# A change to a kernel

A Trainium2 kernel in raw Bass for eight cores. Each change is traced through the code before it is run; then its result is given, and at the end why.

## The inputs

The reference program's inputs, by name, type and shape, before any split over the cores:

~~~text
x: float32 [16, 512, 512]
ctx_1024: float32 [16, 512, 512]
g_xattn: float32 [1]
g_ffn: float32 [1]
L0_ffn_w1: float32 [2048, 512]
L0_ffn_b1: float32 [2048]
L0_ffn_w2: float32 [512, 2048]
L0_ffn_b2: float32 [512]
~~~

## The kernel

This version passes the check below. Parts that the changes do not touch are left out, as marked.

~~~python
from contextlib import ExitStack
import numpy as np
import concourse.bass as bass
from concourse import mybir
ALU = mybir.AluOpType
ACT = mybir.ActivationFunctionType
F32 = mybir.dt.float32
BF16 = mybir.dt.bfloat16
F16 = mybir.dt.float16
F8 = mybir.dt.float8e4
CORES = 8
P = 128
HEADS = 16
LOCAL = 128
NEG = -1e9
EPS = 1e-5
BLK = 4
DC = 4
GRP = 4
GROUPS = HEADS // GRP
PAIRS = HEADS // 2
HALF = 2
BIG = 3.0e38
ROWS = 3 * (512 // HEADS)
QUERIES = 3
K_DIRECT, Q_DIRECT = 2, 1
PROBS = 3
PE_SUMS = 12
W1_STAGES = 4
W2_PIECES = 16
EXP_LAG = 2
NMAX_LAG = GRP
NMAXT_LAG = GRP + 2
ST_LAG = 8
EXPT_LAG = ST_LAG + 1
SELECT_LAG = EXPT_LAG + GRP - 1
PV_LAG = ST_LAG + 8
ONES_LAG = PV_LAG + 1
PICK_AT = HEADS - GRP + ONES_LAG + 2
SPARE = 3 * P
MAXIMA = slice(512 - P // 2, 512)
LAST_PV = HEADS - GRP + PV_LAG
OUT_COPY_AT = LAST_PV + 1
OUT_AT = LAST_PV + 3
ATTN_AT = OUT_AT
X1_AT = ATTN_AT + 1
STATS2_AT = X1_AT + 1
NORM2_AT = STATS2_AT + 2
XT_AT = NORM2_AT + 1
QT_AT = -20
STATS1_AT, NORM1_AT, Q_HI_AT, Q_LO_AT = QT_AT - 7, QT_AT - 5, QT_AT - 4, QT_AT - 2
KT_AT = -24
K_HI_AT, K_LO_AT = KT_AT - 6, KT_AT - 5
Q_LATER = {1: 11, 2: 8}
FFN_AT = HEADS * (HALF - 1) + XT_AT + 2
FFN1_RATE, FFN2_RATE = 8, 4
WARM_UP = 24
FILLED = range(4, 40)
W1_AT, W1_STEP = 8, 4
W2_AT, W2_STEP = FFN_AT - 4, 2
BULK_AT, BULK_STEP = 16, 8
def window(qb):
    lo, hi = max(0, qb - 1), min(BLK - 1, qb + 1)
    return lo, hi - lo + 1, (lo - qb + 1) * P
def key_due(t, at, blocks):
    return [n for n in range(K_DIRECT, blocks) if t == at + HEADS * n]
def query_due(t, at, blocks):
    return [n for n in range(Q_DIRECT, blocks) if t == at + HEADS * n + Q_LATER.get(n, 0)]
def head(t, lag, blocks):
    s = t - lag
    return [(s // HEADS, s % HEADS, s)] if 0 <= s < HEADS * blocks else []
def unit(t, lag, blocks):
    return [(n, h // GRP, s // GRP) for n, h, s in head(t, lag, blocks) if h % GRP == 0]
def flamingo_block(nc, x, ctx_in, g_xattn, g_ffn, w1t, b1t, w2t, b2, picks, out):
    NB, N, D = x.shape
    FT = w1t.shape[0]
    F = FT * P
    DH = D // HEADS
    SCALE = float(DH) ** -0.5
    BLOCKS = NB * BLK
    HALVES = BLOCKS // HALF
    FFN1_SLOTS = FT * 3 * DC // FFN1_RATE
    FFN2_SLOTS = FT // FFN2_RATE
    FFN_SLOTS = FFN1_SLOTS + HALF * FFN2_SLOTS
    assert N == BLK * P and D == DC * P and F == FT * P and FFN_SLOTS == HALF * HEADS
    def due(t, at):
        return [n for n in range(BLOCKS) if t == HEADS * n + at]
    def ffn1_done_at(s, f):
        return FFN_AT + FFN_SLOTS * s + (3 * DC * (f + 1) - 1) // FFN1_RATE
    def ffn2_done_at(n):
        return FFN_AT + FFN_SLOTS * (n // HALF) + FFN1_SLOTS + FFN2_SLOTS * (n % HALF + 1) - 1
    def sums_on_pe(u):
        return u < PE_SUMS
    def ones_due(t):
        return [u for n, g, u in unit(t, ONES_LAG, BLOCKS) if sums_on_pe(u)]
    def picks_due(t):
        return [n for n in range(BLOCKS) if t == HEADS * n + PICK_AT and sums_on_pe(GROUPS * n)]
    def maxima_due(t, beside_transposed):
        return [(n, g, u) for n, g, u in unit(t, NMAXT_LAG, BLOCKS) if sums_on_pe(u) == beside_transposed]
    T_TILES = [t for t in range(FFN_AT + FFN_SLOTS * HALVES)
               if head(t, ST_LAG, BLOCKS) or ones_due(t) or maxima_due(t, True)]
    S_TILES = [t for t in range(FFN_AT + FFN_SLOTS * HALVES)
               if head(t, 0, BLOCKS) or picks_due(t) or maxima_due(t, False)]
    CLOCK = range(0, FFN_AT + FFN_SLOTS * HALVES + 4)
    with ExitStack() as stack:
        def sb(name, shape, dt):
            return stack.enter_context(nc.sbuf_tensor(name, shape, dt))
        def bank(name):
            return stack.enter_context(nc.psum_tensor(name, [P, 512], F32))
        def sem(name):
            return stack.enter_context(nc.semaphore(name))
        ctx_sb = [sb(f"ctx_sb{b}", [P, BLK, D], F32) for b in range(NB)]
        x1 = [sb(f"x1_{b}", [P, BLK, D], F32) for b in range(NB)]
        norm1 = sb("norm1", [P, D], F32)
        norm2 = sb("norm2", [P, 2, D], F32)
        q_split = sb("q_split", [P, 2, HEADS, 2, DH], F16)
        k_split = sb("k_split", [P, 2, HEADS, 2, DH], F16)
        queries = sb("queries", [P, QUERIES, HEADS, P], F16)
        keys = sb("keys", [P, BLK, HEADS, P], F16)
        packed_k = sb("packed_k", [P, PAIRS, P], F16)
        packed_q = sb("packed_q", [P, PAIRS, P], F16)
        w1_hi = sb("w1_hi", [P, DC, F], F16)
        w1_lo = sb("w1_lo", [P, DC, F], BF16)
        w2_q = sb("w2_q", [P, FT, D], F8)
        xt_hi = sb("xt_hi", [P, DC, 2, HALF, P], F16)
        xt_lo = sb("xt_lo", [P, DC, 2, HALF, P], F16)
        hq = sb("hq", [P, FT, 2, HALF * P], F8)
        masked = sb("masked", [P, 3, 3 * P], F32)
        probs_t = sb("probs_t", [P, PROBS, GRP, 3 * P], F32)
        nmax = sb("nmax", [P, 2, P], F16)
        out_t = sb("out_t", [P, GROUPS * P], F32)
        sums_t = sb("sums_t", [P, GROUPS * P], F32)
        attn = sb("attn", [P, D], F32)
        y16 = sb("y16", [P, HALF, D], F16)
        y = sb("y", [P, HALF, D], F32)
        mask = sb("mask", [P, 3 * P], F32)
        ident = sb("ident", [P, P], F32)
        ident16 = sb("ident16", [P, P], F16)
        ones = sb("ones", [P, DH], F32)
        b1_sb = sb("b1_sb", [P, FT], F32)
        b2_q = sb("b2_q", [P, D], F16)
        gates = sb("gates", [P, 2], F32)
        tg = sb("tg", [P, 2], F32)
        nbias = sb("nbias", [P, BLOCKS * HEADS], F32)
        sums = sb("sums", [P, BLOCKS, HEADS], F32)
        rsum = sb("rsum", [P, HEADS], F32)
        stats1 = sb("stats1", [P, BLOCKS, 6], F32)
        aggr1 = sb("aggr1", [P, BLOCKS, 2], F32)
# ... lines 149 to 158 left out
        o_bank = bank("o_bank")
        m_bank = bank("m_bank")
# ... lines 161 to 173 left out
        k_hi_done, k_lo_done = sem("k_hi_done"), sem("k_lo_done")
        qT_done, q_even, q_odd = sem("qT_done"), sem("q_even"), sem("q_odd")
        kT_done, k_even, k_odd = sem("kT_done"), sem("k_even"), sem("k_odd")
        k_lo_first, kT_first, k_rows_first = sem("k_lo_first"), sem("kT_first"), sem("k_rows_first")
        q_hi_first, q_lo_first, qT_first = sem("q_hi_first"), sem("q_lo_first"), sem("qT_first")
        q_rows_first = sem("q_rows_first")
        k_even_first, k_odd_first = sem("k_even_first"), sem("k_odd_first")
        q_even_first, q_odd_first = sem("q_even_first"), sem("q_odd_first")
        q_packed, k_packed = sem("q_packed"), sem("k_packed")
        q_rows = [sem(f"q_rows{i}") for i in range(QUERIES)]
        k_rows = [sem(f"k_rows{i}") for i in range(BLK)]
        scores_done, max_done, exp_done = sem("scores_done"), sem("max_done"), sem("exp_done")
        nmax_hi_done, nmax_done, sums_done = sem("nmax_hi_done"), sem("nmax_done"), sem("sums_done")
        nmaxT_done, nmax_rows = sem("nmaxT_done"), sem("nmax_rows")
        st_done, expt_done, sel_done, pv_done = sem("st_done"), sem("expt_done"), sem("sel_done"), sem("pv_done")
        sums_copied, sums_picked, rsum_done = sem("sums_copied"), sem("sums_picked"), sem("rsum_done")
        out_copied, outT_done, attn_done, x1_done = sem("out_copied"), sem("outT_done"), sem("attn_done"), sem("x1_done")
        stats2_done, aggr2_done, veps2_done = sem("stats2_done"), sem("aggr2_done"), sem("veps2_done")
        rstd2_done, norm2_done = sem("rstd2_done"), sem("norm2_done")
        xT_done, xt_hi_done, xt_lo_done = sem("xT_done"), sem("xt_hi_done"), sem("xt_lo_done")
        ffn1_done, hq_done, ffn2_done = sem("ffn1_done"), sem("hq_done"), sem("ffn2_done")
        y16_done, y_done = sem("y16_done"), sem("y_done")
        x_rows = x.rearrange("b (t p) d -> (b t) p d", p=P)
        out_rows = out.rearrange("b (t p) d -> (b t) p d", p=P)
        ctx_rows = ctx_in.rearrange("b (t p) d -> (b t) p d", p=P)
        def x1_of(n):
            return x1[n // BLK][:, n % BLK, :]
        def ctx_of(n):
            return ctx_sb[n // BLK][:, n % BLK, :]
        def by_head(rows):
            return rows.rearrange("p (h d) -> p h d", h=HEADS)
        def place(h):
            return h % 2 * PAIRS + h // 2
        def group_of(block, g):
            return block.rearrange("p (o e) t -> p o e t", o=2)[:, :, g * GRP // 2:(g + 1) * GRP // 2, :]
        def nmax_broadcast(tile):
            rows = tile[ROWS:P, MAXIMA].bitcast(F16)
            return rows.unsqueeze(1).unsqueeze(1).broadcast_to([P - ROWS, 2, GRP // 2, P])
        def k_rows_of(n):
            return 16 * sum(1 if i < K_DIRECT else 4 for i in range(n % BLK, n + 1, BLK))
        def q_rows_of(n):
            return 16 * sum(1 if i < Q_DIRECT else 4 for i in range(n % QUERIES, n + 1, QUERIES))
        def xt_of(xt, n):
            return xt[:, :, n // HALF % 2, n % HALF, :]
# ... lines 218 to 222 left out
        def last_select(u):
            return sum(1 for v, _, _ in selects if v <= u)
        def width_of(u):
            return window(u // GROUPS % BLK)[1]
        def w1_tile(f):
            return slice(None), slice(None), slice(f * P, (f + 1) * P)
        def w1_stage(f):
            i = f % W1_STAGES
            quarter = FT // 4
            buffer = (hq[:, (i + 1) * quarter:(i + 2) * quarter].rearrange("p f s t -> p (f s t)") if i < 3
                      else y16[:].rearrange("p t d -> p (t d)"))
            return buffer.bitcast(F32).rearrange("p (c o) -> p c o", c=DC)
        def w2_stage(k):
            return y[:, k % 2, :]
# ... lines 237 to 244 left out
        def split_rows(bank):
            return bank[:].bitcast(F16).rearrange("p (h t) -> p h t", h=PAIRS)
        FIRST, SECOND = slice(0, PAIRS // 2), slice(PAIRS // 2, PAIRS)
        def heads_of(pairs):
            return slice(2 * pairs.start, 2 * pairs.stop)
        def early_bank(kind, n, pairs):
            banks = {("qT", 0): (m_bank, f_bank[1]), ("kT", 0): (o_bank, t_bank[0]), ("kT", 1): (f_bank[0], t_bank[1])}
            return banks[kind, n][0 if pairs == FIRST else 1]
        def even_rows(kind, n, pairs):
            return split_rows(early_bank(kind, n, pairs))[0:2 * DH, pairs]
        def odd_rows(kind, n, pairs):
            return split_rows(early_bank(kind, n, pairs))[2 * DH:4 * DH, pairs]
        def both(block, pairs):
            return block.rearrange("p (o e) t -> p o e t", o=2)[:, :, pairs, :]
        block = stack.enter_context(nc.Block())
        @block.sync
        def _(sp):
            sp.dma_start(x1_of(0), x_rows[0]).then_inc(x_landed[0], 16)
            sp.dma_start(ctx_of(0), ctx_rows[0]).then_inc(ctx_landed[0], 16)
            for n in range(1, BLK):
                sp.dma_start(ctx_of(n), ctx_rows[n]).then_inc(ctx_landed[n], 16)
                if n == 1:
                    sp.wait_ge(ctx_landed[n], 16)
                sp.dma_start(x1_of(n), x_rows[n]).then_inc(x_landed[n], 16)
                if n == 1:
                    for kb in range(2):
# ... lines 271 to 321 left out
        def _(pool):
# ... lines 323 to 337 left out
            def k_lo(n):
                pool.wait_ge(k_hi_done, n + 1)
                for pairs, done in ((FIRST, k_lo_first), (SECOND, k_lo_done)):
                    hs = heads_of(pairs)
                    nc.gpsimd.tensor_tensor(k_split[:, n, hs, 0, :], by_head(ctx_of(n))[:, hs], k_split[:, n, hs, 1, :],
                                            ALU.subtract).then_inc(done, 1)
# ... lines 344 to 347 left out
            for t in CLOCK:
# ... lines 349 to 352 left out
                for n, g, u in unit(t, SELECT_LAG, BLOCKS):
                    pool.wait_ge(expt_done, GRP * (u + 1))
                    for v, col, before in selects:
                        if v == u:
                            corner = probs_t[:, u % PROBS, :, col:col + P]
                            nc.gpsimd.affine_select(out=corner, in_=corner, compare_op=ALU.is_ge, fill=0.0, base=0,
                                                    pattern=[[0, GRP], [-1 if before else 1, P]],
                                                    channel_multiplier=1 if before else -1).then_inc(sel_done, 1)
                for n in due(t, STATS2_AT + 1):
                    pool.wait_ge(veps2_done, n + 1)
# ... lines 363 to 370 left out
                for k in range(W2_PIECES):
                    if t == W2_AT + W2_STEP * k:
                        pool.wait_ge(w2_landed[k % 2], 16 * (k // 2 + 1))
                        nc.gpsimd.tensor_copy(w2_q[:, k, :], w2_stage(k), saturate=False).then_inc(w2_done, 1)
                for f in range(FT):
                    for part in range(2):
# ... lines 377 to 383 left out
        def _(act):
            def k_hi(n):
                act.wait_ge(ctx_landed[n], 16)
                if n >= 2:
                    act.wait_ge(kT_done, n - 1)
                nc.scalar.activation(k_split[:, n % 2, :, 1, :], by_head(ctx_of(n)), ACT.Copy).then_inc(k_hi_done, 1)
            def q_odd_copy(pairs, ready, done):
                act.wait_ge(ready, 1)
                nc.scalar.activation(queries[0:2 * DH, 0, PAIRS:HEADS, :][:, pairs], odd_rows("qT", 0, pairs),
                                     ACT.Copy).then_inc(done, 1)
            def k_odd_copy(n, pairs, ready, done):
                act.wait_ge(ready, n + 1)
                nc.scalar.activation(keys[0:2 * DH, n, PAIRS:HEADS, :][:, pairs], odd_rows("kT", n, pairs),
                                     ACT.Copy).then_inc(done, 1)
            k_hi(0)
            act.wait_ge(norm1_done, 1)
            for pairs, done in ((FIRST, q_hi_first), (SECOND, q_hi_done)):
                hs = heads_of(pairs)
                nc.scalar.activation(q_split[:, 0, hs, 0, :], by_head(norm1[:])[:, hs], ACT.Copy).then_inc(done, 1)
            k_hi(1)
            q_odd_copy(FIRST, qT_first, q_odd_first)
# ... lines 405 to 409 left out
            k_hi(2)
            act.wait_ge(q_even, 1)
            act.wait_ge(q_odd, 1)
            nc.scalar.activation(both(queries[2 * DH:3 * DH, 0], SECOND), both(queries[0:DH, 0], SECOND),
                                 ACT.Copy).then_inc(q_rows[0], 16)
            for n in range(K_DIRECT):
                act.wait_ge(k_even, n + 1)
                act.wait_ge(k_odd, n + 1)
                nc.scalar.activation(both(keys[2 * DH:3 * DH, n], SECOND), both(keys[DH:2 * DH, n], SECOND),
                                     ACT.Copy).then_inc(k_rows[n], 16)
            for t in CLOCK:
                for s in range(HALVES):
                    for f in range(FT):
                        if t == ffn1_done_at(s, f) + 1:
                            act.wait_ge(ffn1_done, s * FT + f + 1)
                            if s == 0 and f in (FT // 4, FT // 2, 3 * FT // 4):
                                act.wait_ge(w1_lo_done, 2 * (FT - W1_STAGES + 4 * f // FT))
                            nc.scalar.activation(hq[:, f, s % 2, :], f_bank[(f + 1) % 2][:, 0:HALF * P], ACT.Relu,
                                                 bias=b1_sb[:, f:f + 1], saturate=False).then_inc(hq_done, 1)
                if t == 12:
                    act.wait_ge(small_in, 64)
                    nc.scalar.activation(tg[:], gates[:], ACT.Tanh).then_inc(gates_ready, 1)
                if t - 1 in T_TILES:
                    tile = t_bank[T_TILES.index(t - 1) % 2]
                    for u in ones_due(t - 1):
                        act.wait_ge(sums_done, u + 1)
                        for n, h, m in head(t - 1, ST_LAG, BLOCKS):
                            act.wait_ge(st_done, m + 1)
                        if u % GROUPS == 0 and u > 0:
                            act.wait_ge(sums_picked, u // GROUPS)
                        nc.scalar.activation(sums_t[:, u % GROUPS * P:(u % GROUPS + 1) * P], tile[:, SPARE:SPARE + P],
                                             ACT.Copy).then_inc(sums_copied, 1)
                    for n, h, m in head(t - 1, ST_LAG, BLOCKS):
                        u, width = m // GRP, window(n % BLK)[1]
                        act.wait_ge(st_done, m + 1)
                        if h % GRP == 0 and u >= PROBS:
                            act.wait_ge(pv_done, u - PROBS + 1)
                            if sums_on_pe(u - PROBS):
                                act.wait_ge(sums_done, u - PROBS + 1)
                        nc.scalar.activation(probs_t[:, u % PROBS, h % GRP, 0:width * P], tile[:, 0:width * P],
                                             ACT.Exp, scale=SCALE).then_inc(expt_done, 1)
                    for n, g, u in maxima_due(t - 1, True):
                        act.wait_ge(nmaxT_done, u + 1)
                        nc.scalar.activation(group_of(queries[ROWS:P, n % QUERIES], g), nmax_broadcast(tile),
                                             ACT.Copy).then_inc(nmax_rows, 1)
                for n, h, m in head(t, EXP_LAG, BLOCKS):
                    if not sums_on_pe(m // GRP):
                        act.wait_ge(max_done, m + 1)
                        scaled = masked[:, m % 3, 0:window(n % BLK)[1] * P]
                        nc.scalar.activation(scaled, scaled, ACT.Exp, bias=nbias[:, m:m + 1], scale=-1.0,
                                             accum_out=sums[:, n, h:h + 1]).then_inc(exp_done, 1)
                for f in range(FT):
                    if t == W1_AT + W1_STEP * f:
                        act.wait_ge(w1_landed[f % W1_STAGES], 16 * (f // W1_STAGES + 1))
                        nc.scalar.activation(w1_hi[w1_tile(f)], w1_stage(f), ACT.Copy).then_inc(w1_hi_done, 1)
                for n in due(t, XT_AT):
                    act.wait_ge(xT_done, n + 1)
                    if n >= 2 * HALF:
                        act.wait_ge(ffn1_done, FT * (n // HALF - 1))
                    nc.scalar.activation(xt_of(xt_hi, n), m_bank[:].rearrange("p (c t) -> p c t", c=DC),
                                         ACT.Copy).then_inc(xt_hi_done, 1)
                for n in query_due(t, Q_HI_AT, BLOCKS):
                    act.wait_ge(norm1_done, n + 1)
                    if n >= 2:
                        act.wait_ge(qT_done, n - 1)
                    nc.scalar.activation(q_split[:, n % 2, :, 0, :], by_head(norm1[:]), ACT.Copy).then_inc(q_hi_done, 1)
                for n in key_due(t, K_HI_AT, BLOCKS):
                    if n > 2:
                        k_hi(n)
        @block.vector
        def _(dve):
            def q_even_copy(pairs, ready, done):
                dve.wait_ge(ready, 1)
                nc.vector.tensor_copy(queries[0:2 * DH, 0, 0:PAIRS, :][:, pairs], even_rows("qT", 0, pairs)).then_inc(done, 1)
            def k_even_copy(n, pairs, ready, done):
                dve.wait_ge(ready, n + 1)
                nc.vector.tensor_copy(keys[0:2 * DH, n, 0:PAIRS, :][:, pairs], even_rows("kT", n, pairs)).then_inc(done, 1)
            def q_third_rows(pairs, even, odd, done, by):
                dve.wait_ge(even, 1)
                dve.wait_ge(odd, 1)
                nc.vector.tensor_copy(both(queries[2 * DH:3 * DH, 0], pairs), both(queries[0:DH, 0], pairs)).then_inc(done, by)
            def k_third_rows(n, pairs, even, odd, done, by):
                dve.wait_ge(even, n + 1)
                dve.wait_ge(odd, n + 1)
                nc.vector.tensor_copy(both(keys[2 * DH:3 * DH, n], pairs), both(keys[DH:2 * DH, n], pairs)).then_inc(done, by)
            dve.wait_ge(x_landed[0], 16)
            nc.vector.bn_stats(stats1[:, 0, :], x1_of(0)).then_inc(stats1_done, 1)
            dve.wait_ge(stats1_done, 1)
            nc.vector.bn_aggr(aggr1[:, 0, :], stats1[:, 0, :]).then_inc(aggr1_done, 1)
# ... lines 499 to 501 left out
            nc.vector.tensor_scalar(norm1[:], x1_of(0), aggr1[:, 0, 0:1],
                                    rstd1[:, 0:1], ALU.subtract, ALU.mult).then_inc(norm1_done, 1)
            dve.wait_ge(norm1_done, 1)
            for pairs, ready, done in ((FIRST, q_hi_first, q_lo_first), (SECOND, q_hi_done, q_lo_done)):
# ... lines 506 to 516 left out
            for t in CLOCK:
                for n in key_due(t, KT_AT + 1, BLOCKS):
                    dve.wait_ge(kT_done, n + 1)
                    if n > K_DIRECT:
                        dve.wait_ge(k_rows[(n - 1) % BLK], k_rows_of(n - 1))
                    nc.vector.tensor_copy(packed_k[:], split_rows(m_bank)
                        ).then_inc(k_packed, 1)
                for n in query_due(t, QT_AT + 1, BLOCKS):
                    dve.wait_ge(qT_done, n + 1)
                    if n > Q_DIRECT:
                        dve.wait_ge(q_rows[(n - 1) % QUERIES], q_rows_of(n - 1))
                    nc.vector.tensor_copy(packed_q[:], split_rows(m_bank)
                        ).then_inc(q_packed, 1)
                if t == 0:
                    dve.wait_ge(consts_ready, 8)
                if t == 14:
                    dve.wait_ge(small_in, 64)
                    nc.vector.tensor_copy(b2_q[:], norm2[:, 1, :]).then_inc(b2_ready, 1)
                for n in due(t, OUT_COPY_AT):
                    dve.wait_ge(pv_done, GROUPS * (n + 1))
                    if n > 0:
                        dve.wait_ge(outT_done, n)
                    nc.vector.tensor_copy(out_t[:], o_bank[:]).then_inc(out_copied, 1)
                for n in due(t, STATS2_AT):
                    dve.wait_ge(x1_done, n + 1)
                    nc.vector.bn_stats(stats2[:, n, :], x1_of(n)).then_inc(stats2_done, 1)
                    dve.wait_ge(stats2_done, n + 1)
                    nc.vector.bn_aggr(aggr2[:, n, :], stats2[:, n, :]).then_inc(aggr2_done, 1)
                    dve.wait_ge(aggr2_done, n + 1)
                    nc.vector.tensor_scalar(veps2[:, n:n + 1], aggr2[:, n, 1:2], EPS, None, ALU.add).then_inc(veps2_done, 1)
                for n in due(t, NORM2_AT):
                    dve.wait_ge(rstd2_done, n + 1)
                    if n >= 2:
                        dve.wait_ge(xT_done, n - 1)
                    nc.vector.tensor_scalar(norm2[:, n % 2, :], x1_of(n), aggr2[:, n, 0:1],
                                            rstd2[:, n:n + 1], ALU.subtract, ALU.mult).then_inc(norm2_done, 1)
                for n in range(BLOCKS):
                    if t == ffn2_done_at(n) + 1:
# ... lines 555 to 563 left out
                for n, g, u in unit(t, NMAX_LAG, BLOCKS):
                    if not sums_on_pe(u):
                        dve.wait_ge(max_done, GRP * (u + 1))
                        dve.wait_ge(nmaxT_done, u - 1)
                        nc.vector.tensor_scalar(nmax[:, u % 2, ROWS:ROWS + GRP], nbias[:, GRP * u:GRP * (u + 1)], 1 / SCALE, None,
                                                ALU.mult).then_inc(nmax_hi_done, 1)
                if t in S_TILES:
                    tile = s_bank[S_TILES.index(t) % 2]
                    for n, h, m in head(t, 0, BLOCKS):
# ... lines 573 to 576 left out
                            if m == 0:
                                dve.wait_ge(nmax_ready, 1)
                            if h % GRP == 0 and u >= 2:
                                dve.wait_ge(nmaxT_done, u - 1)
                            scale, least = -1.0, nmax[:, u % 2, ROWS + h % GRP:ROWS + h % GRP + 1]
                        else:
                            if not sums_on_pe((m - 3) // GRP):
                                dve.wait_ge(exp_done, m - 3 - PE_SUMS * GRP + 1)
                            scale, least = -SCALE, nbias[:, m:m + 1]
                        nc.vector.tensor_tensor_reduce(masked[:, m % 3, 0:width * P], tile[:, 0:width * P],
                                                       mask[:, col:col + width * P], scale, BIG, ALU.add, ALU.min,
                                                       accum_out=least).then_inc(max_done, 1)
                    for n, g, u in maxima_due(t, False):
                        dve.wait_ge(nmaxT_done, u + 1)
                        nc.vector.tensor_copy(group_of(queries[ROWS:P, n % QUERIES], g), nmax_broadcast(tile)).then_inc(nmax_rows, 1)
                    for n in picks_due(t):
                        dve.wait_ge(sums_picked, n + 1)
                        if n > 0:
                            dve.wait_ge(attn_done, n)
                        nc.vector.reciprocal(rsum[:], tile[:, SPARE:SPARE + HEADS]).then_inc(rsum_done, 1)
                if t in range(K_DIRECT):
                    k_even_copy(t, SECOND, kT_done, k_even)
                for n in due(t, ATTN_AT):
                    if not sums_on_pe(GROUPS * n):
                        dve.wait_ge(attn_done, n)
                        dve.wait_ge(exp_done, HEADS * (n + 1) - GRP * PE_SUMS)
                        nc.vector.reciprocal(rsum[:], sums[:, n, :]).then_inc(rsum_done, 1)
                    dve.wait_ge(rsum_done, n + 1)
                    dve.wait_ge(outT_done, n + 1)
                    if n > 0:
                        dve.wait_ge(x1_done, n)
                    nc.vector.tensor_tensor(by_head(attn[:]), by_head(m_bank[:]),
                                            rsum[:].unsqueeze(2).broadcast_to([P, HEADS, DH]), ALU.mult).then_inc(attn_done, 1)
                for n in due(t, X1_AT):
                    dve.wait_ge(attn_done, n + 1)
                    if n == 0:
                        dve.wait_ge(gates_ready, 1)
                    nc.vector.scalar_tensor_tensor(out=x1_of(n), in0=attn[:], scalar=tg[:, 0:1], in1=x1_of(n),
                                                   op0=ALU.mult, op1=ALU.add).then_inc(x1_done, 1)
                for n in range(BLOCKS):
                    if t == ffn2_done_at(n) + 2:
                        dve.wait_ge(y16_done, n + 1)
                        if n >= HALF:
                            dve.wait_ge(stored[n % HALF], 16 * (n // HALF))
                        nc.vector.scalar_tensor_tensor(out=y[:, n % HALF, :], in0=y16[:, n % HALF, :], scalar=tg[:, 1:2],
                                                       in1=x1_of(n), op0=ALU.mult, op1=ALU.add).then_inc(y_done, 1)
                for n in query_due(t, STATS1_AT, BLOCKS):
                    dve.wait_ge(x_landed[n], 16)
                    nc.vector.bn_stats(stats1[:, n, :], x1_of(n)).then_inc(stats1_done, 1)
                for n in query_due(t, STATS1_AT, BLOCKS):
                    dve.wait_ge(stats1_done, n + 1)
                    nc.vector.bn_aggr(aggr1[:, n, :], stats1[:, n, :]).then_inc(aggr1_done, 1)
                    dve.wait_ge(aggr1_done, n + 1)
                    nc.vector.tensor_scalar(veps1[:, n:n + 1], aggr1[:, n, 1:2], EPS, None, ALU.add).then_inc(veps1_done, 1)
                for n in query_due(t, NORM1_AT, BLOCKS):
                    dve.wait_ge(rstd1_done, n + 1)
                    dve.wait_ge(q_lo_done, n)
                    nc.vector.tensor_scalar(norm1[:], x1_of(n), aggr1[:, n, 0:1],
                                            rstd1[:, n:n + 1], ALU.subtract, ALU.mult).then_inc(norm1_done, 1)
                for n, g, u in unit(t, NMAX_LAG, BLOCKS):
                    if not sums_on_pe(u):
                        dve.wait_ge(nmax_hi_done, u - PE_SUMS + 1)
                        nc.vector.scalar_tensor_tensor(out=nmax[:, u % 2, ROWS + GRP:ROWS + 2 * GRP], in0=nbias[:, GRP * u:GRP * (u + 1)],
                                                       scalar=1 / SCALE, in1=nmax[:, u % 2, ROWS:ROWS + GRP], op0=ALU.mult,
                                                       op1=ALU.subtract).then_inc(nmax_done, 1)
        @block.tensor
        def _(pe):
            pe.wait_ge(consts_ready, 6)
            def wait_m_bank(i):
                if i == 0:
                    pe.wait_ge(q_even_first, 1)
                    pe.wait_ge(q_odd_first, 1)
                else:
                    _, _, kind, n = jobs[i - 1]
                    if kind == "kT":
                        pe.wait_ge(k_packed, n - K_DIRECT + 1)
                    elif kind == "qT":
                        pe.wait_ge(q_packed, n - Q_DIRECT + 1)
                    elif kind == "out":
                        pe.wait_ge(attn_done, n + 1)
                    else:
                        pe.wait_ge(xt_lo_done, n + 1)
            def wait_t_bank(k):
                if k < 2:
                    pe.wait_ge(k_even, k + 1)
                    pe.wait_ge(k_odd, k + 1)
                else:
                    for _, _, m in head(T_TILES[k - 2], ST_LAG, BLOCKS):
                        pe.wait_ge(expt_done, m + 1)
                    for u in ones_due(T_TILES[k - 2]):
                        pe.wait_ge(sums_copied, u + 1)
                    for _, _, u in maxima_due(T_TILES[k - 2], True):
                        pe.wait_ge(nmax_rows, u + 1)
            def transpose_maxima(tile, u):
                nc.tensor.transpose(tile[:, MAXIMA].bitcast(F16), nmax[:, u % 2, :], ident16[:]).then_inc(nmaxT_done, 1)
            def transpose_pairs(to, split, pairs=slice(0, PAIRS)):
                for pair in range(pairs.start, pairs.stop):
                    last = nc.tensor.transpose(split_rows(to)[:, pair],
                                               split[:, 2 * pair:2 * pair + 2].rearrange("p h a d -> p (h a d)"), ident16[:])
                return last
            def m_bank_jobs(t, place):
                for i, (at, when, kind, n) in enumerate(jobs):
# ... lines 679 to 681 left out
                    if kind == "kT":
                        pe.wait_ge(k_lo_done, n + 1)
                        transpose_pairs(m_bank, k_split[:, n % 2]).then_inc(kT_done, 1)
                    elif kind == "qT":
                        pe.wait_ge(q_lo_done, n + 1)
                        transpose_pairs(m_bank, q_split[:, n % 2]).then_inc(qT_done, 1)
                    else:
                        if kind == "out":
                            pe.wait_ge(out_copied, n + 1)
                        else:
                            pe.wait_ge(norm2_done, n + 1)
                        src = out_t[:] if kind == "out" else norm2[:, n % 2, :]
                        for c in range(DC):
                            last = nc.tensor.transpose(m_bank[:, c * P:(c + 1) * P], src[:, c * P:(c + 1) * P], ident[:])
                        last.then_inc(outT_done if kind == "out" else xT_done, 1)
            def ffn(t, part):
                s, n = divmod(t - FFN_AT, FFN_SLOTS)
                if not 0 <= s < HALVES:
                    return
                if n < FFN1_SLOTS:
                    for k in range(part * FFN1_RATE // 2, (part + 1) * FFN1_RATE // 2):
# ... lines 703 to 716 left out
                        if i == 3 * DC - 1:
                            last.then_inc(ffn1_done, 1)
                else:
                    tb, n = divmod(n - FFN1_SLOTS, FFN2_SLOTS)
# ... lines 721 to 730 left out
                    if f == FT - 1:
                        last.then_inc(ffn2_done, 1)
            for _ in range(WARM_UP):
                nc.tensor.matmul(f_bank[1][:, 0:P], ident[:], ident[:], start=True, stop=True)
# ... lines 735 to 743 left out
            for t in CLOCK:
# ... lines 745 to 754 left out
                for n, h, m in head(t, ST_LAG, BLOCKS):
# ... lines 756 to 761 left out
                    for j in range(width):
                        last = nc.tensor.matmul(tile[:, j * P:(j + 1) * P], keys[:, lo + j, place(h), :],
                                                queries[:, n % QUERIES, place(h), :], start=True, stop=True)
                    last.then_inc(st_done, 1)
                if t in FILLED:
                    if t == FILLED.start:
                        pe.wait_ge(q_even, 1)
                        pe.wait_ge(q_odd, 1)
                    nc.tensor.matmul(f_bank[1][:], ident16[:], ident16[:].unsqueeze(1).broadcast_to([P, 4, P]),
                                     start=True, stop=True)
                if t in S_TILES:
                    k = S_TILES.index(t)
                    tile = s_bank[k % 2]
                    if k >= 2:
                        for n, h, m in head(S_TILES[k - 2], 0, BLOCKS):
                            pe.wait_ge(max_done, m + 1)
                        for n in picks_due(S_TILES[k - 2]):
                            pe.wait_ge(rsum_done, n + 1)
                        for _, _, u in maxima_due(S_TILES[k - 2], False):
                            pe.wait_ge(nmax_rows, u + 1)
                    for _, _, u in maxima_due(t, False):
                        pe.wait_ge(nmax_done, u - PE_SUMS + 1)
                        transpose_maxima(tile, u)
                    for n in picks_due(t):
                        pe.wait_ge(sums_copied, GROUPS * (n + 1))
                        for g in range(GROUPS):
                            last = nc.tensor.matmul(tile[:, SPARE + g * GRP:SPARE + (g + 1) * GRP], sums_t[:, g * P:(g + 1) * P],
                                                    ident[:, 0:P:DH], start=True, stop=True)
                        last.then_inc(sums_picked, 1)
                for n, h, m in head(t, 0, BLOCKS):
                    b, qb = divmod(n, BLK)
                    lo, width, _ = window(qb)
                    if m == 0:
                        pe.wait_ge(q_rows_first, 1)
                        pe.wait_ge(k_rows_first, K_DIRECT)
                    if h == (HEADS // 2 if n == 0 else 0):
                        pe.wait_ge(q_rows[n % QUERIES], q_rows_of(n))
                        for kb in range(0 if qb == 0 else qb + 1, lo + width):
                            pe.wait_ge(k_rows[kb], k_rows_of(b * BLK + kb))
                    nc.tensor.matmul(tile[:, 0:width * P], queries[0:ROWS, n % QUERIES, place(h), :],
                                     keys[0:ROWS, lo:lo + width, place(h), :], start=True, stop=True).then_inc(scores_done, 1)
                if t < FILLED.start:
                    nc.tensor.matmul(o_bank[:], ident16[:], ident16[:].unsqueeze(1).broadcast_to([P, 4, P]),
                                     start=True, stop=True)
# ... lines 806 to 810 left out
                for n, g, u in unit(t, PV_LAG, BLOCKS):
# ... lines 812 to 814 left out
                    if g == 0 and n > 0:
                        pe.wait_ge(out_copied, n)
                    for step, j in enumerate([own, *(i for i in range(width) if i != own)]):
                        if step > 0:
                            pe.wait_ge(sel_done, last_select(u) - width + 1 + step)
                        for h4 in range(GRP):
                            at = (g * GRP + h4) * DH
                            last = nc.tensor.matmul(o_bank[h4 * DH:(h4 + 1) * DH, g * P:(g + 1) * P],
                                                    ctx_sb[n // BLK][:, lo + j, at:at + DH],
                                                    probs_t[:, u % PROBS, h4, j * P:(j + 1) * P],
                                                    start=(step == 0), stop=(step == width - 1))
                    last.then_inc(pv_done, 1)
                for u in ones_due(t + 1):
                    k = T_TILES.index(t + 1)
# ... lines 829 to 831 left out
                    for j in range(width_of(u)):
                        for h4 in range(GRP):
                            last = nc.tensor.matmul(t_bank[k % 2][h4 * DH:(h4 + 1) * DH, SPARE:SPARE + P], ones[:],
                                                    probs_t[:, u % PROBS, h4, j * P:(j + 1) * P],
                                                    start=(j == 0), stop=(j == width_of(u) - 1))
                    last.then_inc(sums_done, 1)
def kernel(**inputs):
    import concourse.bacc as bacc
# ... lines 840 to 857 left out
    for name, a in arrays.items():
        shape = (per_core,) + a.shape[1:] if name in own else a.shape
        args.append(nc.dram_tensor(f"in_{name}", shape, mybir.dt.from_np(a.dtype), kind="ExternalInput").ap())
    args.append(nc.dram_tensor("out_y", (per_core,) + arrays["x"].shape[1:], F32, kind="ExternalOutput").ap())
# ... lines 862 to 864 left out
        rows = slice(c * per_core, (c + 1) * per_core)
# ... lines 866 to 869 left out
~~~

## The check

Each version is built for the chip and then run in the instruction-level simulator with its race detector on. The run must end, and the outputs must be finite and agree with the reference within bounds. A version can fail by a data race, a semaphore race, a deadlock, NaN or inf, wrong values, a read of memory that it has not written, or a refusal by the build. The simulator fills memory that was never written with NaN and refuses most reads of bytes that still belong to an earlier tile.

## Change 1, to the kernel above

~~~diff
--- before.py
+++ after.py
@@ -36,7 +36,7 @@
 SELECT_LAG = EXPT_LAG + GRP - 1
 PV_LAG = ST_LAG + 8
 ONES_LAG = PV_LAG + 1
-PICK_AT = HEADS - GRP + ONES_LAG + 2
+RSUM_AT = HEADS - GRP + ONES_LAG + 1
 SPARE = 3 * P
 MAXIMA = slice(512 - P // 2, 512)
 LAST_PV = HEADS - GRP + PV_LAG
@@ -93,14 +93,12 @@
         return u < PE_SUMS
     def ones_due(t):
         return [u for n, g, u in unit(t, ONES_LAG, BLOCKS) if sums_on_pe(u)]
-    def picks_due(t):
-        return [n for n in range(BLOCKS) if t == HEADS * n + PICK_AT and sums_on_pe(GROUPS * n)]
     def maxima_due(t, beside_transposed):
         return [(n, g, u) for n, g, u in unit(t, NMAXT_LAG, BLOCKS) if sums_on_pe(u) == beside_transposed]
     T_TILES = [t for t in range(FFN_AT + FFN_SLOTS * HALVES)
                if head(t, ST_LAG, BLOCKS) or ones_due(t) or maxima_due(t, True)]
     S_TILES = [t for t in range(FFN_AT + FFN_SLOTS * HALVES)
-               if head(t, 0, BLOCKS) or picks_due(t) or maxima_due(t, False)]
+               if head(t, 0, BLOCKS) or maxima_due(t, False)]
     CLOCK = range(0, FFN_AT + FFN_SLOTS * HALVES + 4)
     with ExitStack() as stack:
         def sb(name, shape, dt):
@@ -130,6 +128,7 @@
         nmax = sb("nmax", [P, 2, P], F16)
         out_t = sb("out_t", [P, GROUPS * P], F32)
         sums_t = sb("sums_t", [P, GROUPS * P], F32)
+        rsum_t = sb("rsum_t", [P, GROUPS * P], F32)
         attn = sb("attn", [P, D], F32)
         y16 = sb("y16", [P, HALF, D], F16)
         y = sb("y", [P, HALF, D], F32)
@@ -186,7 +185,7 @@
         nmax_hi_done, nmax_done, sums_done = sem("nmax_hi_done"), sem("nmax_done"), sem("sums_done")
         nmaxT_done, nmax_rows = sem("nmaxT_done"), sem("nmax_rows")
         st_done, expt_done, sel_done, pv_done = sem("st_done"), sem("expt_done"), sem("sel_done"), sem("pv_done")
-        sums_copied, sums_picked, rsum_done = sem("sums_copied"), sem("sums_picked"), sem("rsum_done")
+        sums_copied, rsum_done = sem("sums_copied"), sem("rsum_done")
         out_copied, outT_done, attn_done, x1_done = sem("out_copied"), sem("outT_done"), sem("attn_done"), sem("x1_done")
         stats2_done, aggr2_done, veps2_done = sem("stats2_done"), sem("aggr2_done"), sem("veps2_done")
         rstd2_done, norm2_done = sem("rstd2_done"), sem("norm2_done")
@@ -436,7 +435,7 @@
                         for n, h, m in head(t - 1, ST_LAG, BLOCKS):
                             act.wait_ge(st_done, m + 1)
                         if u % GROUPS == 0 and u > 0:
-                            act.wait_ge(sums_picked, u // GROUPS)
+                            act.wait_ge(rsum_done, u // GROUPS)
                         nc.scalar.activation(sums_t[:, u % GROUPS * P:(u % GROUPS + 1) * P], tile[:, SPARE:SPARE + P],
                                              ACT.Copy).then_inc(sums_copied, 1)
                     for n, h, m in head(t - 1, ST_LAG, BLOCKS):
@@ -532,11 +531,17 @@
                 if t == 14:
                     dve.wait_ge(small_in, 64)
                     nc.vector.tensor_copy(b2_q[:], norm2[:, 1, :]).then_inc(b2_ready, 1)
-                for n in due(t, OUT_COPY_AT):
+                for n in range(BLOCKS):
+                    if t != HEADS * n + OUT_COPY_AT + (2 if sums_on_pe(GROUPS * n) else 0):
+                        continue
                     dve.wait_ge(pv_done, GROUPS * (n + 1))
                     if n > 0:
                         dve.wait_ge(outT_done, n)
-                    nc.vector.tensor_copy(out_t[:], o_bank[:]).then_inc(out_copied, 1)
+                    if sums_on_pe(GROUPS * n):
+                        dve.wait_ge(rsum_done, n + 1)
+                        nc.vector.tensor_tensor(out_t[:], o_bank[:], rsum_t[:], ALU.mult).then_inc(out_copied, 1)
+                    else:
+                        nc.vector.tensor_copy(out_t[:], o_bank[:]).then_inc(out_copied, 1)
                 for n in due(t, STATS2_AT):
                     dve.wait_ge(x1_done, n + 1)
                     nc.vector.bn_stats(stats2[:, n, :], x1_of(n)).then_inc(stats2_done, 1)
@@ -589,29 +594,36 @@
                     for n, g, u in maxima_due(t, False):
                         dve.wait_ge(nmaxT_done, u + 1)
                         nc.vector.tensor_copy(group_of(queries[ROWS:P, n % QUERIES], g), nmax_broadcast(tile)).then_inc(nmax_rows, 1)
-                    for n in picks_due(t):
-                        dve.wait_ge(sums_picked, n + 1)
+                for n in due(t, RSUM_AT):
+                    if sums_on_pe(GROUPS * n):
+                        dve.wait_ge(sums_copied, GROUPS * (n + 1))
                         if n > 0:
-                            dve.wait_ge(attn_done, n)
-                        nc.vector.reciprocal(rsum[:], tile[:, SPARE:SPARE + HEADS]).then_inc(rsum_done, 1)
+                            dve.wait_ge(out_copied, n)
+                        nc.vector.reciprocal(rsum_t[:], sums_t[:]).then_inc(rsum_done, 1)
                 if t in range(K_DIRECT):
                     k_even_copy(t, SECOND, kT_done, k_even)
                 for n in due(t, ATTN_AT):
                     if not sums_on_pe(GROUPS * n):
-                        dve.wait_ge(attn_done, n)
+                        if GROUPS * n > PE_SUMS:
+                            dve.wait_ge(attn_done, n - PE_SUMS // GROUPS)
                         dve.wait_ge(exp_done, HEADS * (n + 1) - GRP * PE_SUMS)
                         nc.vector.reciprocal(rsum[:], sums[:, n, :]).then_inc(rsum_done, 1)
-                    dve.wait_ge(rsum_done, n + 1)
-                    dve.wait_ge(outT_done, n + 1)
-                    if n > 0:
-                        dve.wait_ge(x1_done, n)
-                    nc.vector.tensor_tensor(by_head(attn[:]), by_head(m_bank[:]),
-                                            rsum[:].unsqueeze(2).broadcast_to([P, HEADS, DH]), ALU.mult).then_inc(attn_done, 1)
+                        dve.wait_ge(rsum_done, n + 1)
+                        dve.wait_ge(outT_done, n + 1)
+                        if GROUPS * n > PE_SUMS:
+                            dve.wait_ge(x1_done, n)
+                        nc.vector.tensor_tensor(by_head(attn[:]), by_head(m_bank[:]),
+                                                rsum[:].unsqueeze(2).broadcast_to([P, HEADS, DH]), ALU.mult).then_inc(attn_done, 1)
                 for n in due(t, X1_AT):
-                    dve.wait_ge(attn_done, n + 1)
                     if n == 0:
                         dve.wait_ge(gates_ready, 1)
-                    nc.vector.scalar_tensor_tensor(out=x1_of(n), in0=attn[:], scalar=tg[:, 0:1], in1=x1_of(n),
+                    if sums_on_pe(GROUPS * n):
+                        dve.wait_ge(outT_done, n + 1)
+                        rows = m_bank[:]
+                    else:
+                        dve.wait_ge(attn_done, n + 1 - PE_SUMS // GROUPS)
+                        rows = attn[:]
+                    nc.vector.scalar_tensor_tensor(out=x1_of(n), in0=rows, scalar=tg[:, 0:1], in1=x1_of(n),
                                                    op0=ALU.mult, op1=ALU.add).then_inc(x1_done, 1)
                 for n in range(BLOCKS):
                     if t == ffn2_done_at(n) + 2:
@@ -652,8 +664,10 @@
                         pe.wait_ge(k_packed, n - K_DIRECT + 1)
                     elif kind == "qT":
                         pe.wait_ge(q_packed, n - Q_DIRECT + 1)
+                    elif kind == "out" and sums_on_pe(GROUPS * n):
+                        pe.wait_ge(x1_done, n + 1)
                     elif kind == "out":
-                        pe.wait_ge(attn_done, n + 1)
+                        pe.wait_ge(attn_done, n + 1 - PE_SUMS // GROUPS)
                     else:
                         pe.wait_ge(xt_lo_done, n + 1)
             def wait_t_bank(k):
@@ -775,19 +789,11 @@
                     if k >= 2:
                         for n, h, m in head(S_TILES[k - 2], 0, BLOCKS):
                             pe.wait_ge(max_done, m + 1)
-                        for n in picks_due(S_TILES[k - 2]):
-                            pe.wait_ge(rsum_done, n + 1)
                         for _, _, u in maxima_due(S_TILES[k - 2], False):
                             pe.wait_ge(nmax_rows, u + 1)
                     for _, _, u in maxima_due(t, False):
                         pe.wait_ge(nmax_done, u - PE_SUMS + 1)
                         transpose_maxima(tile, u)
-                    for n in picks_due(t):
-                        pe.wait_ge(sums_copied, GROUPS * (n + 1))
-                        for g in range(GROUPS):
-                            last = nc.tensor.matmul(tile[:, SPARE + g * GRP:SPARE + (g + 1) * GRP], sums_t[:, g * P:(g + 1) * P],
-                                                    ident[:, 0:P:DH], start=True, stop=True)
-                        last.then_inc(sums_picked, 1)
                 for n, h, m in head(t, 0, BLOCKS):
                     b, qb = divmod(n, BLK)
                     lo, width, _ = window(qb)
~~~

### Trace

1. Hunks in order.
- `PICK_AT` goes; `RSUM_AT = HEADS - GRP + ONES_LAG + 1` = 12 + 17 + 1 = 30.
- `picks_due` goes, also from `S_TILES`.
- New SBUF buffer `rsum_t`, [P, 512] fp32, 2048 bytes.
- Semaphore `sums_picked` goes.
- ACT: the guard on rewriting `sums_t` becomes `rsum_done`.
- DVE out copy: for PE-summed blocks at offset 31 instead of 29, now `o_bank * rsum_t` into `out_t`.
- DVE: the reciprocal of the picks becomes `reciprocal(rsum_t, sums_t)` at offset 30.
- DVE attn: only for blocks not summed on PE, with `attn_done` counts rebased by 3.
- DVE x1: reads `m_bank` directly for PE-summed blocks.
- PE `wait_m_bank`: `x1_done` or rebased `attn_done`.
- PE: pick matmuls and their waits go.

2. Constants. `FFN_SLOTS` = 1.5 FT + 0.5 FT = 2 FT = 32, so FT = 16. D = 512 and DH = 32. `PE_SUMS` = 12 units makes blocks 0, 1, 2 PE-summed; from block 3 on they are not. The printed large buffers add up to about 160 KB per partition for one batch per core, and 16 KB more for a second. With 2 KB added this stays well below the roughly 208 KiB usable.

3. `S_TILES`. Picks were due at t = 31, 47, 63. All are below 64, so `head(t, 0, BLOCKS)` with at least 4 blocks already holds them. The list and the parity of `s_bank` are the same. The removed PE wait `rsum_done` protected only DVE's read of the SPARE columns of the score tile, which nobody writes or reads now.

4. Does `rsum_t` have the layout of `o_bank`? The ones matmul writes `t_bank[h4*DH:(h4+1)*DH, SPARE:SPARE+P]`, where each of 32 rows holds the sum over keys for head h4 and query column q. ACT copies this to `sums_t[:, g*P:(g+1)*P]`. PV writes `o_bank[h4*DH:(h4+1)*DH, g*P:(g+1)*P]` with queries in columns. Element by element, row h4*32+d and column g*128+q carry the same head and query. The product is the normalised output, and the transpose per c gives [query, g*128 + h4*32 + d], which is head order. `m_bank[:]` is thus the old `attn`.

5. Is all of `sums_t` written before the reciprocal? For n = 0, u = 0..3 are in `ones_due` at t = 17, 21, 25, 29, copied by ACT at 18, 22, 26, 30. DVE at t = 30 waits `sums_copied` >= 4: all 512 columns, all 128 partitions. For n = 2, u = 11 is due at 61 and copied at 62; DVE at 62 waits for 12. No NaN fill is read.

6. Can ACT overwrite `sums_t` too early? u = 4 at ACT t = 34 waits `rsum_done` >= 1, given by the reciprocal of block 0. u = 8 at t = 50 waits for 2, given at 46. Slices u = 5..7 follow on ACT behind that wait. The PE no longer reads `sums_t`, so no other reader needs a guard.

7. `rsum_t` reuse: the reciprocal of n = 1 waits `out_copied` >= 1, raised by the multiply that reads it. RAW: the multiply waits `rsum_done` >= n + 1; the only increments up to then are the n + 1 reciprocals of DVE. The same-engine hazard has its semaphore.

8. Operands. `tensor_tensor` has `o_bank` as its sole PSUM input and `rsum_t` in SBUF. `scalar_tensor_tensor` has `m_bank` in PSUM, `x1_of(n)` in SBUF and a pointer scalar. The Trainium skill's PSUM page allows a VectorE instruction one PSUM tensor input; pointer scalars do not count. All start at partition 0, output goes to SBUF fp32.

9. Does the later read of `o_bank` meet a PE write? Block 0 is read in DVE t = 31. The next PV at g = 0, n = 1 is t = 32, behind `pe.wait_ge(out_copied, n)`. For n = 2 the read is at 63 and the next write at 64, with `out_copied` >= 3. The `o_bank` fillers run only at t < 4. Ordered by semaphore, whatever the timing.

10. `out_t`: DVE waits `outT_done` >= n before writing. For n = 3, at 48 + 29 = 77, it waits for 3, supplied by the job at 63.

11. `m_bank` after the out job. DVE x1 at 32 waits `outT_done` >= 1 and reads the bank. The PE's next job in time is xT of block 0 at 36, since the key and query jobs fall at 8, 24 and 7, 20, 28, and later ones at 40, 44. It waits `x1_done` >= 1 through `wait_m_bank`. That increment comes from the reader itself, so the bank is protected. Part of `m_bank_jobs` is left out; its printed waits suffice here.

12. Rebased counts. Block 3: attn skips the `attn_done` wait because 12 > 12 is false; `rsum_done` reaches 4, `attn_done` reaches 1, and x1 waits for 3 + 1 - 3 = 1. PE after out 3 waits for 1. If there is a block 4: `attn_done` >= 1 before `rsum` is rewritten, `x1_done` >= 4 before `attn` is rewritten, x1 waits for 2. Each matches the exact producer; no wait remains above what is supplied.

13. Deadlock question: PE at t = 31 now waits for `out_copied` from DVE t = 31, which needs DVE 30 and ACT 30. ACT 30 needs `sums_done` (PE t = 28, tail) and `st_done` of m = 21 (PE t = 29). DVE 30 handles its score tile first, needing `scores_done` from PE t = 30. PE 30 waits on none of these. DVE's out copy at 31 is ahead of its score tile for 31, so it does not wait for PE's score matmul 31, which lies after or before the job without effect. No cycle.

14. The tight case is block 2: DVE 62 waits for ACT 62. There ACT first serves `ffn1_done_at(0, 4) + 1` = 54 + 7 + 1 = 62, waiting for PE t = 61 and for `w1_lo_done` >= 26. The producer of the latter is only partly printed. The old PE step 63 already waited `sums_copied` >= 12 and old DVE 63 waited on that, so a cycle would need `w1_lo` piece 12, whose high part ACT writes at t = 56, to depend on DVE slot 62. The printed Pool waits are on `expt_done` and on `veps2_done` from slots 33, 49, 65. Pool's wait at t = 66 lies later than this, so no cycle appears in the printed lines.

15. Removed waits and their side effects. DVE lost `attn_done` before x1 for PE blocks; `outT_done` replaces it, and `gates_ready` still covers `tg` at n = 0. ACT's lost `sums_picked` is covered in step 6. PE's lost `sums_copied` wait still stands in `wait_t_bank` for bank reuse. `bn_stats` still waits `x1_done`. For `x1_of(n)` as an overwritten input, the norm1 read happened before q_split, hence before scores and the out transpose.

16. Numerics: sums of exponentials are positive, as the old reciprocal needed; the fp32 normalisation merely moves before the fp32 transpose.

17. Weighing. No fault was found. The riskiest new access is DVE's direct read of `m_bank` in x1, closed by `pe.wait_ge(x1_done, n + 1)` and `dve.wait_ge(outT_done, n + 1)`. What remains is unseen lines that might use `attn_done`. The forecast is a pass.

Verdict before the run: it passes the check (chance of passing: 91 in 100).

### Result

The version passed the check. It also gave the right result on a Trainium2 chip.

## Why change 1 passed

A near version deadlocked:

~~~text
DeadlockException: Deadlock detected!
simulate(): machine quiescent with 29 timeline(s) still parked — deadlock:
  core 0 I-120: parked on SemWait { wait: SyncWait { sync_type: semaphore, id: 133, ant_name: Some("w1_lo_done"), wait_mode: sem_ge_imm, wait_value: Some(16), wait_reg: None }, receive_overhead_ns: 0 }
  core 0 I-1411: parked on SemWait { wait: SyncWait { sync_type: semaphore, id: 185, ant_name: Some("rsum_done"), wait_mode: sem_ge_imm, wait_value: Some(1), wait_reg: None }, receive_overhead_ns: 7 }
[cut]
~~~

From that version to this one:

~~~diff
--- before.py
+++ after.py
@@ -37,10 +37,10 @@
 PV_LAG = ST_LAG + 8
 ONES_LAG = PV_LAG + 1
-RSUM_AT = HEADS - GRP + ONES_LAG + 2
+RSUM_AT = HEADS - GRP + ONES_LAG + 1
 SPARE = 3 * P
 MAXIMA = slice(512 - P // 2, 512)
 LAST_PV = HEADS - GRP + PV_LAG
-OUT_COPY_AT = LAST_PV + 3
-OUT_AT = LAST_PV + 4
+OUT_COPY_AT = LAST_PV + 1
+OUT_AT = LAST_PV + 3
 ATTN_AT = OUT_AT
 X1_AT = ATTN_AT + 1
@@ -532,5 +532,7 @@
                     dve.wait_ge(small_in, 64)
                     nc.vector.tensor_copy(b2_q[:], norm2[:, 1, :]).then_inc(b2_ready, 1)
-                for n in due(t, OUT_COPY_AT):
+                for n in range(BLOCKS):
+                    if t != HEADS * n + OUT_COPY_AT + (2 if sums_on_pe(GROUPS * n) else 0):
+                        continue
                     dve.wait_ge(pv_done, GROUPS * (n + 1))
                     if n > 0:
~~~

The place most easily broken is the order of two vector-engine instructions in one program. The multiply into `out_t` waits for `rsum_done` >= n + 1, and only the reciprocal into `rsum_t`, issued by the same engine, supplies that count. The reciprocal must therefore stand earlier in that engine's stream.

Here `RSUM_AT` is 12 + 17 + 1 = 30, and the PE-summed copy falls at 29 + 2 = 31. For blocks 0, 1 and 2 the pairs are 30/31, 46/47 and 62/63.

In the near version both constants were 31. Inside one slot the out copy is written before `for n in due(t, RSUM_AT)`. The engine parked on a count that its own later instruction would give. The message shows a park on `rsum_done` with value 1. Likely this is block 0's multiply. The scalar engine's guard for u = 4 waits for the same value, and the message does not name the engine. The park on `w1_lo_done` with value 16 is likely a consequence, but its lines are not printed.

The rule comes from the code: a wait holds its engine's stream. The later slot also fits `OUT_AT` = 31, because by the printed lines PE reaches its out job without needing anything from beyond DVE's copy.

The trace in hindsight. The forecast was right. Steps 7 and 13 decided it, placing the reciprocal at slot 30 and the multiply at 31. Step 7 does name DVE as both waiter and supplier, but neither step compares the order of the two blocks inside a shared slot, which is what broke the near version. Step 17 ranked the `m_bank` read highest instead.

Step 14 is false in "The printed Pool waits are on `expt_done` and on `veps2_done`": `k_hi_done` and `w2_landed` are printed too. Its conclusion also rested on left-out `w1_lo` lines, and step 11 partly on left-out `m_bank_jobs`. The pass settles both doubts for the simulator, and the stated right result on the chip supports them there. Step 3's "which nobody writes or reads now" holds for the columns that the picks used, 384 to 399. `MAXIMA`, columns 448 to 511, also lies past `SPARE` and is still written and read in score tiles, behind its own `nmax_rows` wait. The remaining slots and counts recompute correctly.

To carry over. When a change makes an in-order engine wait on a semaphore that the same engine raises, compare both slots and, if they are equal, the order of the two blocks inside the loop body, for each block index.
